# Transformer block with windowed attention, MLP and top-two mixture of experts

A Trainium2 kernel in raw Bass, and a series of changes to it. Each change is traced through the code, then its result is given.

The kernel handles one row of `x` at a time and overlaps rows: a first pass runs `start` and `attn` for row 0, and each trip i of `Fori` runs `route` and `ffn` for row i beside `attn` for row i + 1. Every operation of these passes is recorded by `op` with its engine, its kind and its waits; each kind has one semaphore, `before` names the previous row's count, and `prime` supplies that count for row 0. TensorE writes `psA` for attention, MLP and routing and `psB` for the expert layers, while ScalarE and VectorE read the banks and GpSimd splits weights and computes the norm powers. A bank of `psA` is guarded by `use`, which records its readers, and `bankwait`, which returns them to the next writer; `("bank", b)` stands for the readers left at the end of an `attn` pass. Large products are three matmuls over high and low float32r halves.

## The inputs

The reference program's inputs, by name, type and shape:

~~~text
L0_attn_x: float32 [16, 512, 256]
L0_attn_qkv_w: float32 [256, 768]
L0_attn_qkv_b: float32 [768]
L0_attn_proj_w: float32 [256, 256]
L0_attn_proj_b: float32 [256]
L0_attn_norm1_g: float32 [256]
L0_attn_norm1_b: float32 [256]
L0_attn_norm2_g: float32 [256]
L0_attn_norm2_b: float32 [256]
L0_attn_fc1_w: float32 [256, 1024]
L0_attn_fc1_b: float32 [1024]
L0_attn_fc2_w: float32 [1024, 256]
L0_attn_fc2_b: float32 [256]
L0_ffn_alpha: float32 []
L0_ffn_w_gate: float32 [256, 8]
L0_ffn_b_gate: float32 [8]
L0_ffn_W1m: float32 [256, 1024]
L0_ffn_b1m: float32 [1024]
L0_ffn_W2m: float32 [1024, 256]
L0_ffn_b2m: float32 [256]
L0_ffn_W1e: float32 [8, 256, 1024]
L0_ffn_b1e: float32 [8, 1024]
L0_ffn_W2e: float32 [8, 1024, 256]
L0_ffn_b2e: float32 [8, 256]
~~~

## The kernel

This version passes the check below. Parts that the changes do not touch are left out, as marked.

~~~python
from contextlib import ExitStack
import concourse.bass as bass
from concourse import mybir
P = 128
EPS = 1e-5
N_POOL = 22
class Plan:
    def __init__(self):
        self.ops, self.count, self.per, self.stage, self.final = [], {}, {}, None, {}
    def op(self, engine, kind, index, make, waits=(), dma=False, apart=False):
        if kind is not None:
            self.per[kind] = self.per.get(kind, 0) + (16 if dma else 1)
            assert (kind, index) not in self.count, (kind, index)
            self.count[(kind, index)] = self.per[kind]
        self.ops.append((self.stage, engine, kind, make, list(waits), 16 if dma else 1, apart))
    def emit(self, name, engine, sems, row_of, last=False):
        for stage, eng, kind, make, waits, amount, apart in self.ops:
            if eng != name or stage not in row_of:
                continue
            row = row_of[stage]
            least = {}
            for w in waits:
# ... lines 23 to 36 left out
    def __init__(self, runs):
        self.runs = runs
def before(kind, index):
    return ((kind, index), Back(1))
def beside(kind, index):
    return ((kind, index), Back(-1))
def build(nc, x, qkv_w, qkv_b, proj_w, proj_b, g1, b1, g2, b2, fc1_w, fc1_b, fc2_w, fc2_b,
          alpha, w_gate, b_gate, W1m, b1m, W2m, b2m, W1e, b1e, W2e, b2e, out):
    f32, f32r, u32 = mybir.dt.float32, mybir.dt.float32r, mybir.dt.uint32
    ALU, ACT, AX = mybir.AluOpType, mybir.ActivationFunctionType, mybir.AxisListType
    ROWS, T, D = x.shape
    HID = fc1_w.shape[1]
    E = w_gate.shape[1]
    KD, KH, NT = D // P, HID // P, T // P
    HD, RAD = 16, 7
    HS = 4
    QB = P // HS
    NB = T // QB
    KW = 48
    G = 2
    UB = NB // 2
    NP_ = UB // 2
    LEFT = 8
    ZW = LEFT + T + 26
    NCH = 3 * KH
    NX = 2 * KH
    RING = 4
    with ExitStack() as ctx:
        def sb(name, shape, dt=f32):
            return ctx.enter_context(nc.sbuf_tensor(name, shape, dt))
        def pair(name, shape):
            return [sb(f"{name}_hi", shape, f32r), sb(f"{name}_lo", shape, f32r)]
# ... lines 69 to 74 left out
        CW = KD * P + D
# ... lines 76 to 85 left out
        kT = sb("kT", [P, ZW])
        qm = sb("qm", [P, 2, UB, HS * QB])
        kb = sb("kb", [P, 2, UB, G * KW])
        vb = sb("vb", [P, NB // 2, KD * G, P])
        pr = sb("pr", [P, 2, 2, G, 4, 64])
        pT = sb("pT", [P, G, NP_, P])
        smax = sb("smax", [P, 2, UB * G])
        rinv = sb("rinv", [P, 4, 2, G, 4])
        hf = sb("hf", [P, 3, T])
        hr = pair("hr", [P, 2, T])
        ident = sb("ident", [P, P])
        band = sb("band", [P, KW])
        hmask = sb("hmask", [P, HS])
        one = sb("one", [1, 1])
        nil = sb("nil", [1, 1])
        ones = one[:, :].to_broadcast([1, P])
        keep = sb("keep", [P, 3])
        bv = sb("bv", [P, D])
        bproj = sb("bproj", [P, D])
        bfc2 = sb("bfc2", [P, D])
        b2all = sb("b2all", [E + 1, D])
        NSM = E * KH + 2 * KH + 2 * KD + 4 * KD
        small = pT[0:NSM, 0, 0, :]
        smallT = sb("smallT", [P, NSM])
# ... lines 110 to 113 left out
        st = sb("st", [P, NT, 6])
        mv = sb("mv", [P, 3, NT, 2])
        ve = sb("ve", [P, 2 * NT])
        rs = sb("rs", [P, 4 * NT])
# ... lines 118 to 124 left out
        NR = 3 * E + 3
        rrow = sb("rrow", [1, NR])
        bc = sb("bc", [P, NR])
        cb = sb("cb", [E + 1, 1])
        b1x = sb("b1x", [P, 2, KH])
        b1t = sb("b1t", [P, KH, E])
        psB = ctx.enter_context(nc.psum_tensor("psB", [P, 4, 512], f32))
        psA = ctx.enter_context(nc.psum_tensor("psA", [P, 4, 512], f32))
# ... lines 133 to 139 left out
        def three(eng, dst, a, b, start, stop):
            for n, (u, v) in enumerate(((0, 0), (0, 1), (1, 0))):
                last = eng.matmul(dst, a[u], b[v], start=start and n == 0, stop=stop and n == 2)
            return last
        freed = {b: None for b in range(4)}
        def use(bank, readers):
            freed[bank] = readers
        def bankwait(bank):
            return [(("bank", bank), Back(1))] if freed[bank] is None else list(freed[bank])
# ... lines 149 to 154 left out
            def load2(sp, row, s=s, e=e, m=m):
                ex = regs[e]
                return sp.dma_start(raw[:, s, KD * P:], W2e[bass.ds(ex, 1), m * P:(m + 1) * P, :].rearrange("a p n -> p (a n)"))
# ... lines 158 to 160 left out
        def ffn_split(n):
            s = n % RING
            free = ("down", KH + n - RING) if n >= RING else before("down", NCH - RING + n)
            op("pool", "w_hi", n, lambda g, r, s=s: g.tensor_scalar(wx[0][:, s, :], raw[:, s, :], 1.0, 0.0, ALU.mult, ALU.add),
               [(f"raw{s}", (n, 1)), free], apart=True)
            op("pool", "w_lo", n, lambda g, r, s=s: g.tensor_tensor(wx[1][:, s, :], raw[:, s, :], wx[0][:, s, :].bitcast(f32), ALU.subtract),
               [("w_hi", n)])
        def chunk_weights(m):
# ... lines 169 to 171 left out
            return ([[w[:, s, k * P:(k + 1) * P] for w in wx] for k in range(KD)], [w[:, s, KD * P:] for w in wx])
        def h_split(kinds, m, pos, fpos, up_key, src, func, bias, h_free, t_free):
            op("act", kinds[0], m, lambda a, r: a.activation(hf[:, fpos, :], src, func, bias=bias), [up_key] + t_free)
            op("act", kinds[1], m, lambda a, r: a.activation(hr[0][:, pos, :], hf[:, fpos, :], ACT.Copy),
               [(kinds[0], m)] + h_free)
            op("dve", kinds[2], m, lambda v, r: v.tensor_tensor(hr[1][:, pos, :], hf[:, fpos, :], hr[0][:, pos, :].bitcast(f32), ALU.subtract),
# ... lines 178 to 180 left out
            waits = [("z3_lo", 1)] if m == 0 else []
            if m >= KH:
                waits += [("w_lo", m - KH)]
            waits += [("gelu", m - 2)] if m >= 2 else [before("gelu", NCH - 2 + m)]
            def mm(pe, r, m=m):
                for k in range(KD):
                    last = three(pe, psB[:, m % 2, :], w1[k], [z[:, k, :] for z in z3], k == 0, k == KD - 1)
                return last
            op("pe", "up", m, mm, waits)
        SPLIT = 20
        TR3 = 32
        order = [("f", m) for m in range(SPLIT)] + [("m", m) for m in range(KH)] + [("f", m) for m in range(SPLIT, NCH)]
        def ring_free(q, depth, ffn_kind, mlp_kind):
            me, m = order[q]
            prev, n = order[q - depth]
            if me == "m":
                return [(mlp_kind, n)] if prev == "m" else [before(ffn_kind, n)]
            own = [(ffn_kind, m - depth)] if m >= depth else []
            if q < depth:
                return [before(ffn_kind, NCH - depth + q)]
            return [beside(mlp_kind, n)] + own if prev == "m" else [(ffn_kind, n)]
        def hidden_free(q):
            return ring_free(q, 2, "down", "mdown"), ring_free(q, 3, "h_lo", "mh_lo")
        def ffn_hidden(m, q):
# ... lines 205 to 208 left out
            h_free, t_free = hidden_free(q)
            h_split(("gelu", "h_hi", "h_lo"), m, q % 2, q % 3, ("up", m), psB[:, m % 2, :], ACT.Gelu_apprx_tanh, bias,
                    h_free, t_free + ([("b1x", 1)] if m == KH else []))
        def ffn_down(m, q):
# ... lines 213 to 217 left out
            def mm(pe, r, j=j, m=m):
                for i in range(NT):
                    a = [h[:, q % 2, i * P:(i + 1) * P] for h in hr]
                    last = three(pe, psB[:, 2 + i // 2, (i % 2) * D:(i % 2 + 1) * D], a, w2,
                                 j == 0 and i % 2 == 0, j == KH - 1 and i % 2 == 1)
                return last
            op("pe", "down", m, mm, waits)
            if j == KH - 1:
                for h in range(2):
                    waits = [("down", m)] + ([("acc", (f - 1, h))] if f else [("acc0", 0)])
                    c = bc[:, 3 * E + f:3 * E + f + 1]
                    sl = acc[:, 2 * h:2 * h + 2, :].rearrange("p i n -> p (i n)")
                    op("dve", "acc", (f, h), lambda v, r, h=h, c=c, sl=sl: v.scalar_tensor_tensor(
                        sl, psB[:, 2 + h, :], c, sl, ALU.mult, ALU.add), waits)
        regs = {}
        def route_load():
            def load(sp, row):
                for e in range(2):
                    regs[e] = sp.value_load(idx[0:1, e:e + 1], min_val=0, max_val=E - 1)
            op("sp", None, None, lambda sp, row: load(sp, row), [("idx", 0)], apart=True)
        def route_bcast():
            b = 1
            def mm(pe, r):
                pe.matmul(psA[:, b, 0:NR], ones, rrow[:, :], start=True, stop=True)
                return pe.matmul(psA[0:E + 1, b, 256:257], rrow[:, 2 * E:3 * E + 1], one[:, :], start=True, stop=True)
            op("pe", "route1", 0, mm, [("rrow", 6), ("bank", b)])
            op("dve", "cb", 0, lambda v, r: v.tensor_copy(cb[:, :], psA[0:E + 1, b, 256:257]),
               [("route1", 0), before("route2", 0)])
            op("dve", "bc", 0, lambda v, r: v.tensor_copy(bc[:, :], psA[:, b, 0:NR]), [before("acc", (2, 1)), before("b1x", 1)])
            for k in range(2):
                op("dve", "b1t", k, lambda v, r, k=k: v.tensor_tensor(
                    b1t[:, :, :], smallT[:, oE:oE + E * KH].rearrange("p (e c) -> p c e", e=E),
                    bc[:, k * E:(k + 1) * E].unsqueeze(1).to_broadcast([P, KH, E]), ALU.mult),
                   [("bc", 0)] + ([("b1x", 0)] if k else []))
                op("dve", "b1x", k, lambda v, r, k=k: v.tensor_reduce(b1x[:, k, :], b1t[:, :, :], AX.X, ALU.add),
                   [("b1t", k), before("gelu", NCH - 1)])
        def route_bias():
            b = 1
            op("pe", "route2", 0, lambda pe, r: pe.matmul(psA[:, b, 0:D], cb[:, :].to_broadcast([E + 1, P]), b2all[:, :], start=True, stop=True),
               [("cb", 0), ("bc", 0)])
            op("dve", "acc0", 0, lambda v, r: v.tensor_tensor(
                acc[:, :, :], sx[:, :, :], psA[:, b, 0:D].unsqueeze(1).to_broadcast([P, NT, D]), ALU.add),
               [("route2", 0), before("store", 0), ("x2", 1)])
            use(b, [before("acc0", 0)])
        def norm_before(kind, i, n):
            return before(kind, (2, i) if i is not None else 2) if n == 1 else \
                (kind, (1 - n // 2, i) if i is not None else 1 - n // 2)
        def stats(n, src, ready):
            for i in range(NT):
                op("dve", "st", (n, i), lambda v, r, i=i: v.bn_stats(st[:, i, :], src[:, i, :]),
                   (ready[i] if i < len(ready) else []) + [norm_before("mv", i, n)])
            for i in range(NT):
                op("dve", "mv", (n, i), lambda v, r, i=i, n=n: v.bn_aggr(mv[:, n, i, :], st[:, i, :]),
                   [("st", (n, i))] + ([before("rstd", n)] if i == 0 else []), apart=True)
        def power(n, adds, free):
            w = len(adds) * NT
            at = (0, 2 * NT, 3 * NT)[n]
            for j, (a_, b_) in enumerate(adds):
                op("pool", "vare", (n, j), lambda g, r, j=j, a_=a_, b_=b_: g.tensor_scalar(
                    ve[:, j * NT:(j + 1) * NT], mv[:, n, :, 1], a_, b_, ALU.mult, ALU.add),
                   [("mv", (n, NT - 1)), norm_before("rstd", None, n)], apart=True)
            op("pool", "rstd", n, lambda g, r: g.tensor_tensor(rs[:, at:at + w], ve[:, 0:w], mhalf[:, 0:w], ALU.pow),
               [("vare", (n, len(adds) - 1))] + free)
            return rs[:, at:at + w]
        def norm1_stats():
            stats(0, xin, [[("xload", 0)]])
        def norm1_power():
            power(0, [(1.0, EPS), (1.0 + EPS, EPS * EPS)], [("y", NT - 1)])
        def norm1_z():
            for i in range(NT):
                op("dve", "z", (0, i), lambda v, r, i=i: v.tensor_scalar(
                    tm[:, i, :], xin[:, i, :], mv[:, 0, i, 0:1], rs[:, NT + i:NT + i + 1], ALU.subtract, ALU.mult),
                   [("rstd", 0), ("tr3", 1)] if i == 0 else [])
        def first_norm1():
            for i in range(NT):
                op("dve", "st0", i, lambda v, r, i=i: v.bn_stats(st[:, i, :], xin[:, i, :]))
                op("dve", "mv0", i, lambda v, r, i=i: v.bn_aggr(mv[:, 0, i, :], st[:, i, :]), [("st0", i)], apart=True)
            for j, (a_, b_) in enumerate(((1.0, EPS), (1.0 + EPS, EPS * EPS))):
                op("pool", "vare0", j, lambda g, r, j=j, a_=a_, b_=b_: g.tensor_scalar(
                    ve[:, j * NT:(j + 1) * NT], mv[:, 0, :, 1], a_, b_, ALU.mult, ALU.add), [("mv0", NT - 1)], apart=True)
            op("pool", "rstd0", 0, lambda g, r: g.tensor_tensor(rs[:, 0:2 * NT], ve[:, :], mhalf[:, :], ALU.pow), [("vare0", 1)])
            for i in range(NT):
                op("dve", "z0", i, lambda v, r, i=i: v.tensor_scalar(
                    tm[:, i, :], xin[:, i, :], mv[:, 0, i, 0:1], rs[:, NT + i:NT + i + 1], ALU.subtract, ALU.mult),
                   [("rstd0", 0)] if i == 0 else [])
            op("pe", None, None, lambda pe, r: None, [("z0", NT - 1)])
        def norm1_y():
            for i in range(NT):
                op("dve", "y", i, lambda v, r, i=i: v.tensor_scalar(
# ... lines 307 to 311 left out
            def mm(pe, r):
                for i in range(NT):
                    last = pe.transpose(psA[:, bank, i * P:(i + 1) * P], tm[:, i, c * P:(c + 1) * P], ident[:, :])
                return last
            op("pe", kind, c, mm, waits + bankwait(bank))
        def split_T(kind, c, bank, src_key, gain, bias, dst, off, free, banks_reader):
# ... lines 318 to 322 left out
            op("dve", kind + "_lo", c, lambda v, r: v.tensor_tensor(
                dst[1][:, c, off:off + T], zf[:, :], dst[0][:, c, off:off + T].bitcast(f32), ALU.subtract),
               [(kind + "_hi", c)])
        def split_plain(kind, c, bank, src_key, dst, off, free, accum=None):
            op("act", kind + "_hi", c, lambda a, r: a.activation(dst[0][:, c, off:off + T], psA[:, bank, :], ACT.Identity, accum_out=accum)
               if accum is not None else a.activation(dst[0][:, c, off:off + T], psA[:, bank, :], ACT.Identity),
# ... lines 329 to 332 left out
            use(bank, [(kind + "_lo", c)])
        def tr1(c):
            transposes("tr1", c, 2 + c, [before("z", (0, NT - 1))])
            zf_free = ("t1_lo", 0) if c else before("t2_lo", 1)
            split_T("t1", c, 2 + c, ("tr1", c), smallT[:, oG1 + c:oG1 + c + 1], smallT[:, oB1 + c:oB1 + c + 1],
                    zT, LEFT, [before("mup", KH - 1)], zf_free)
        def project_qk(c, which, bank):
            col = which * D + c * P
            def mm(pe, r):
                for k in range(KD):
                    last = three(pe, psA[:, bank, :], [w[:, k, col:col + P] for w in wqkv],
                                 [z[:, k, LEFT:LEFT + T] for z in zT], k == 0, k == KD - 1)
                return last
            op("pe", "qk", (c, which), mm, [("t1_lo", 1)] + bankwait(bank))
        def keys(c):
            project_qk(c, 1, 0)
            j = KD + c
            op("act", "kT", c, lambda a, r: a.activation(
                kT[:, LEFT:LEFT + T], psA[:, 0, :], ACT.Identity, bias=smallT[:, oQK + j:oQK + j + 1]),
               [("qk", (c, 1)), ("kb", (1, 1)) if c else before("kb", (3, 1))])
            use(0, [("kT", c)])
            for th in range(2):
                u = 2 * c + th
                for g in range(G):
                    rows = slice(64 * g, 64 * g + 64)
                    first = kT[rows, LEFT - RAD + th * UB * QB:LEFT - RAD + th * UB * QB + 1]
                    win = bass.AP(first.tensor, first.offset, [first.ap[0], [QB, UB], [1, KW]])
                    op("act", "kb", (u, g), lambda a, r, th=th, g=g, rows=rows, win=win: a.activation(
                        kb[rows, th, :, g * KW:(g + 1) * KW], win, ACT.Copy),
                       [("kT", c), ("score", (u - 2, 1)) if c else before("score", (u + 2, 1))])
        q_bank = (3, 1)
        def queries(c):
            project_qk(c, 0, q_bank[c])
        def query_blocks(u):
            c, th = divmod(u, 2)
            for s in range(HS):
                op("dve", "qm", (u, s), lambda v, r, s=s: v.tensor_scalar(
                    qm[:, th, :, s * QB:(s + 1) * QB],
                    psA[:, q_bank[c], th * UB * QB:(th + 1) * UB * QB].rearrange("p (b q) -> p b q", q=QB),
                    smallT[:, oQK + c:oQK + c + 1], hmask[:, s:s + 1], ALU.add, ALU.mult),
                   [("qk", (c, 0)), ("score", (u - 2, 1)) if c else before("score", (u + 2, 1))])
            use(q_bank[c], [("qm", (u, HS - 1))])
        def values(n):
            bank = (2, 2, 2, 3)[n]
            def mm(pe, r):
                for j in range(2):
                    base = LEFT - RAD + (4 * n + j) * QB
                    for k in range(KD):
                        last = three(pe, psA[:, bank, j * D:(j + 1) * D], [z[:, k, base:base + P] for z in zT],
                                     [w[:, k, 2 * D:] for w in wqkv], k == 0, k == KD - 1)
                return last
            op("pe", "val", n, mm, [("t1_lo", 1)] + bankwait(bank))
            for j in range(2):
                i = 2 * n + j
                kc = 0 if i == 0 else 2 if i == NB // 2 - 1 else 1
                for s in range(2):
                    rows = slice(64 * s, 64 * s + 64)
                    op("dve", "vb", (i, s), lambda v, r, i=i, j=j, s=s, rows=rows, kc=kc: v.scalar_tensor_tensor(
                        vb[rows, i, :, 64 * s:64 * s + 64], bv[rows, :].rearrange("p (g n) -> p g n", n=64),
                        keep[rows, kc:kc + 1], psA[rows, bank, j * D:(j + 1) * D].rearrange("p (g n) -> p g n", n=64),
                        ALU.mult, ALU.add),
                       [("val", n), before("av", (3, 1))])
            use(bank, [("vb", (2 * n + 1, 1))])
        def place(j):
            return 2 * (j % 2) + j // 2
        def score(u, b0):
            th = u % 2
            for h in range(2):
                bank = b0 + h
                def mm(pe, r, h=h, bank=bank):
                    for j in range(4):
                        b = 4 * h + j
                        dst = psA[:, bank, 0:4 * G * KW].rearrange("p (g b k) -> p g b k", g=G, k=KW)[:, :, place(j), :]
                        last = pe.matmul(dst, qm[:, th, b, :], kb[:, th, b, :].rearrange("p (g k) -> p g k", g=G),
                                         start=True, stop=True)
                    return last
                op("pe", "score", (u, h), mm, [("qm", (u, HS - 1)), ("kb", (u, 1))] + bankwait(bank))
                op("dve", "masked", (u, h), lambda v, r, h=h, bank=bank: v.scalar_tensor_tensor(
                    pr[:, th, h, :, :, 0:KW].rearrange("p g b k -> p (g b) k"),
# ... lines 412 to 415 left out
        def unit_scores(u):
            return pr[:, u % 2, :, :, :, 0:KW].rearrange("p t g b k -> p (t g b) k")
        def shift(u):
            th, s = u % 2, unit_scores(u)
            op("dve", "smax", u, lambda v, r: v.tensor_reduce(smax[:, th, :], s, AX.X, ALU.max), [("masked", (u, 1))])
            op("dve", "shift", u, lambda v, r: v.tensor_tensor(
                s, s, smax[:, th, :].unsqueeze(2).to_broadcast([P, UB * G, KW]), ALU.subtract), [("smax", u)])
        def exp(u):
            s = unit_scores(u)
            op("act", "exp", u, lambda a, r: a.activation(s, s, ACT.Exp), [("shift", u)])
        def sums(u):
            th, s = u % 2, unit_scores(u)
            op("dve", "ssum", u, lambda v, r: v.tensor_reduce(smax[:, th, :], s, AX.X, ALU.add), [("exp", u)])
            op("dve", "rinv", u, lambda v, r: v.reciprocal(
                rinv[:, u, :, :, :].rearrange("p t g b -> p (t g b)"), smax[:, th, :]), [("ssum", u)])
        def probT(u, b0):
            th = u % 2
            for g in range(G):
                bank = b0 + g
                def mm(pe, r, g=g, bank=bank):
                    for j in range(NP_):
                        last = pe.transpose(psA[:, bank, j * P:(j + 1) * P], pr[:, th, j // 2, g, 2 * (j % 2):2 * (j % 2) + 2, :].rearrange("p b k -> p (b k)"), ident[:, :])
                    return last
                op("pe", "trp", (u, g), mm, [("exp", u)] + bankwait(bank))
                op("act", "pT", (u, g), lambda a, r, g=g, bank=bank: a.activation(
                    pT[:, g, :, :].rearrange("p j q -> p (j q)"), psA[:, bank, :], ACT.Copy),
                   [("trp", (u, g)), ("av", (u - 1, g)) if u else before("av", (3, g))])
                use(bank, [("pT", (u, g))])
        def attend(u, b0):
            c, th = divmod(u, 2)
            for g in range(G):
                bank = b0 + g
                def mm(pe, r, g=g, bank=bank):
                    for j in range(NP_):
                        last = pe.matmul(psA[:, bank, j * P:(j + 1) * P], pT[:, g, j, :],
                                         vb[:, th * NP_ + j, c * G + g, :], start=True, stop=True)
                    return last
# ... lines 453 to 464 left out
            for g in range(G):
                use(b0 + g, [("att", (u, HS - 1, P // QB - 1))])
        def attT(c, bank):
            transposes("trA", c, bank, [("att", (3, HS - 1, P // QB - 1))])
            split_plain("tA", c, bank, ("trA", c), zT, LEFT, [("val", NB // 4 - 1), ("qk", (1, 0))])
        def project(b0):
            for h in range(2):
                bank = b0 + h
                def mm(pe, r, h=h, bank=bank):
                    for j in range(2):
                        i = 2 * h + j
                        for k in range(KD):
                            last = three(pe, psA[:, bank, j * D:(j + 1) * D],
                                         [z[:, k, LEFT + i * P:LEFT + (i + 1) * P] for z in zT],
                                         [w[:, k, :] for w in wproj], k == 0, k == KD - 1)
                    return last
# ... lines 481 to 484 left out
                use(bank, [("x1", h)])
        def norm2_stats():
            stats(1, y, [[("x1", 0)], [], [("x1", 1)], []])
            power(1, [(1.0, EPS)], [before("z", (1, NT - 1))])
        def shortcut():
            op("pool", "sx", 0, lambda g, r: g.tensor_tensor(sx[:, :, :], xin[:, :, :], y[:, :, :], ALU.add),
               [("x1", 1), before("acc0", 0)])
            op("pool", "sxb", 0, lambda g, r: g.tensor_tensor(
                sx[:, :, :], sx[:, :, :], bfc2[:, :].unsqueeze(1).to_broadcast([P, NT, D]), ALU.add), [("sx", 0)])
        def norm2_apply():
            for i in range(NT):
                op("dve", "z", (1, i), lambda v, r, i=i: v.tensor_scalar(
                    tm[:, i, :], y[:, i, :], mv[:, 1, i, 0:1], rs[:, 2 * NT + i:2 * NT + i + 1], ALU.subtract, ALU.mult),
                   [("rstd", 1), ("trA", 1)] if i == 0 else [])
        def tr2(c, bank):
            transposes("tr2", c, bank, [("z", (1, NT - 1))])
            split_T("t2", c, bank, ("tr2", c), smallT[:, oG2 + c:oG2 + c + 1], smallT[:, oB2 + c:oB2 + c + 1],
                    zT, LEFT, [("proj", 1)], ("t2_lo", 0) if c else ("t1_lo", 1))
        def mlp_up(m):
            def mm(pe, r):
                for k in range(KD):
                    last = three(pe, psA[:, m % 2, :], [w[:, k, m * P:(m + 1) * P] for w in wf1],
                                 [z[:, k, LEFT:LEFT + T] for z in zT], k == 0, k == KD - 1)
                return last
# ... lines 509 to 514 left out
        def mlp_down(m, q):
            def mm(pe, r):
                for i in range(NT):
                    a = [h[:, q % 2, i * P:(i + 1) * P] for h in hr]
                    last = three(pe, psA[:, 2 + i // 2, (i % 2) * D:(i % 2 + 1) * D], a, [w[:, m, :] for w in wf2],
                                 m == 0 and i % 2 == 0, m == KH - 1 and i % 2 == 1)
                return last
            op("pe", "mdown", m, mm, [("mh_lo", m)] + (bankwait(2) + bankwait(3) if m == 0 else []))
            if m == KH - 1:
                for h in range(2):
                    sl = sx[:, 2 * h:2 * h + 2, :].rearrange("p i n -> p (i n)")
                    op("dve", "x2", h, lambda v, r, h=h, sl=sl: v.tensor_tensor(sl, sl, psA[:, 2 + h, :], ALU.add),
                       [("mdown", KH - 1), ("sxb", 0)])
                    use(2 + h, [("x2", h)])
        def xload():
            op("sp", "xload", 0, lambda sp, r: sp.dma_start(
                xin[:, :, :], x[bass.ds((r + 1) % ROWS, 1), :, :].rearrange("a (i p) n -> p (a i) n", p=P)),
               [("sx", 0), ("y", NT - 1)], dma=True)
        def norm3_stats():
            stats(2, sx, [[("x2", 0)], [], [("x2", 1)], []])
            power(2, [(1.0, EPS)], [before("z", (2, NT - 1))])
        def norm3_apply():
            for i in range(NT):
                op("dve", "z", (2, i), lambda v, r, i=i: v.tensor_scalar(
                    tm[:, i, :], sx[:, i, :], mv[:, 2, i, 0:1], rs[:, 3 * NT + i:3 * NT + i + 1], ALU.subtract, ALU.mult),
                   [("rstd", 2), ("tr2", 1)] if i == 0 else [])
        def tr3(c, bank):
            transposes("tr3", c, bank, [("z", (2, NT - 1))])
            split_plain("z3", c, bank, ("tr3", c), z3, 0, [before("up", NCH - 1), before("router", 0)], msum[:, c:c + 1])
        def router(bank):
            def mm(pe, r):
                for k in range(KD):
                    last = pe.matmul(psA[0:1, bank, 0:E], msum[:, k:k + 1], wg[:, k, :], start=k == 0, stop=k == KD - 1)
                return last
            op("pe", "router", 0, mm, [("z3_hi", 1)] + bankwait(bank))
            use(bank, [("lg", 0)])
            op("dve", "lg", 0, lambda v, r: v.scalar_tensor_tensor(
                lg[:, :], psA[0:1, bank, 0:E], 1.0 / T, bg[:, :], ALU.mult, ALU.add), [("router", 0)])
            op("dve", "m8", 0, lambda v, r: v.max(m8[:, :], lg[:, :]), [("lg", 0)], apart=True)
            op("dve", "idx", 0, lambda v, r: v.max_index(idx[:, :], m8[:, :], lg[:, :]), [("m8", 0), before(f"raw{RING - 1}", (NX - 1, 1))], apart=True)
        def route_row():
            op("dve", "tw", 0, lambda v, r: v.tensor_tensor(tw[:, 0:1], m8[:, 0:1], m8[:, 1:2], ALU.subtract), [("m8", 0)])
            op("act", "tanh", 0, lambda a, r: a.activation(tw[:, 1:2], tw[:, 0:1], ACT.Tanh, scale=0.5), [("tw", 0)])
            op("dve", "idf", 0, lambda v, r: v.tensor_copy(idf[:, :], idx[:, 0:2]), [("idx", 0)])
            for k in range(2):
                op("dve", "rrow", k, lambda v, r, k=k: v.tensor_scalar(
                    rrow[:, k * E:(k + 1) * E], iota[:, :], idf[:, k:k + 1], None, ALU.is_equal),
                   [("idf", 0), before("route1", 0)])
            for k in range(2):
                op("dve", "rrow", 2 + k, lambda v, r, k=k: v.tensor_scalar(
                    tw[:, 2 + k:3 + k], tw[:, 1:2], 0.5 - k, 0.5, ALU.mult, ALU.add), [("tanh", 0)])
            op("dve", "rrow", 4, lambda v, r: v.tensor_scalar(
                rrow[:, 3 * E + 1:3 * E + 3], tw[:, 2:4], al[:, 1:2], None, ALU.mult), [("rrow", 3)])
            op("dve", "rrow", 5, lambda v, r: v.tensor_scalar(
                rrow[:, 2 * E:3 * E], rrow[:, 0:E], rrow[:, 3 * E + 1:3 * E + 2], None, ALU.mult), [("rrow", 4)])
            op("dve", "rrow", 6, lambda v, r: v.scalar_tensor_tensor(
                rrow[:, 2 * E:3 * E], rrow[:, E:2 * E], rrow[:, 3 * E + 2:3 * E + 3], rrow[:, 2 * E:3 * E], ALU.mult, ALU.add),
               [("rrow", 5)])
        pieces = []
        qkv_v = qkv_w.rearrange("(k p) n -> p k n", p=P)
        for k in range(KD):
            for h in range(2):
                c = slice(h * 3 * D // 2, (h + 1) * 3 * D // 2)
                pieces.append((qkv_v[:, k, c], [w[:, k, c] for w in wqkv], None))
        pieces.append((proj_w.rearrange("(k p) n -> p k n", p=P), [w[:, :, :] for w in wproj], KD))
        def first_layer(w, dst):
# ... lines 581 to 601 left out
        start_steps = []
        def weights(a, b):
            def f():
                for n in range(a, b):
                    s = n % RING
                    _, dst, _ = pieces[n]
                    op("sp", f"praw{s}", n, lambda sp, r, n=n: sp.dma_start(raw_piece(n), pieces[n][0]),
                       [("p_lo", n - RING)] if n >= RING else [], dma=True)
                    op("act", "p_hi", n, lambda a, r, n=n, dst=dst: a.activation(dst[0], raw_piece(n), ACT.Copy), [(f"praw{s}", n)])
                    op("dve", "p_lo", n, lambda v, r, n=n, dst=dst: v.tensor_tensor(
                        dst[1], raw_piece(n), dst[0].bitcast(f32), ALU.subtract), [("p_hi", n)])
            start_steps.append(f)
            return f
        def ready(n):
            def f():
                op("pe", None, None, lambda pe, r: None, [("p_lo", n - 1)])
            start_steps.append(f)
            return f
        def table(n, func):
            return lambda: op("act", "table", n, lambda a, r: a.activation(nil[:, :], one[:, :], func),
                              [("table", n - 1) if n else before("table", 2)])
        def both(f, *args):
            return lambda: [f(*a) for a in args]
        GELU_TANH = ACT.Gelu_apprx_tanh
        steps = {
            -1: [table(0, GELU_TANH), route_load, weights(0, 4), both(tr1, (0,))],
            0: [both(tr1, (1,)), route_row],
            1: [ready(4), both(keys, (0,)), weights(4, 6)],
            2: [route_bcast, both(queries, (0,)), both(query_blocks, (0,))],
            3: [both(query_blocks, (1,)), both(values, (0,)), weights(6, 8)],
            4: [norm1_y, route_bias, both(score, (0, 0)), both(shift, (0,)), both(values, (1,))],
            5: [both(score, (1, 0)), both(shift, (1,)), weights(8, 10)],
            6: [both(exp, (0,), (1,)), both(keys, (1,)), both(queries, (1,)), both(query_blocks, (2,)), both(sums, (0,))],
            7: [both(query_blocks, (3,)), both(values, (2,)), both(probT, (0, 0))],
            8: [both(values, (3,)), both(sums, (1,)), weights(10, 12)],
            9: [both(attend, (0, 2)), both(probT, (1, 0)), both(score, (2, 0))],
            10: [both(shift, (2,)), both(attend, (1, 2)), both(score, (3, 0)), both(shift, (3,)), both(exp, (2,), (3,)), weights(12, 13)],
            11: [both(sums, (2,)), both(probT, (2, 0)), both(sums, (3,))],
            12: [both(attend, (2, 2)), both(probT, (3, 0))],
            13: [both(attend, (3, 2))],
            14: [both(attT, (0, 0), (1, 1)), ready(5)],
            15: [both(project, (2,)), norm2_stats],
            16: [norm2_apply, table(1, ACT.Gelu)],
            17: [both(tr2, (0, 0), (1, 1)), ready(13)],
            SPLIT: [shortcut],
            SPLIT + 3: [xload, weights(13, 17)],
            SPLIT + 5: [weights(17, 21)],
            SPLIT + 6: [norm1_stats, norm1_power],
            SPLIT + 7: [table(2, GELU_TANH)],
            SPLIT + 9: [norm3_stats],
            SPLIT + 10: [norm3_apply],
            TR3: [both(tr3, (0, 0), (1, 1)), norm1_z],
            TR3 + 1: [both(router, (0,))],
        }
        route_steps = (route_load, route_row, route_bcast, route_bias)
        def run_steps(s):
            for f in steps.get(s, ()):
                p.stage = "route" if f in route_steps else "start" if f in start_steps else "attn"
                f()
        p.stage = "start"
        first_norm1()
        run_steps(-1)
        loads = 0
        for q in range(len(order) + 2):
            if q < len(order):
                kind, m = order[q]
                if kind == "f":
# ... lines 669 to 696 left out
        sems = {k: ctx.enter_context(nc.semaphore(f"s_{k}")) for k in p.per}
        start = {k: ctx.enter_context(nc.semaphore(f"c_{k}")) for k in
                 ("x", "small", "rows", "pool", "dve", "smallT", "smallP")}
        p.idle = ctx.enter_context(nc.semaphore("c_idle"))
        def prime(engine, name):
            for k in p.per:
                if any(o[1] == name and o[2] == k for o in p.ops):
                    engine.sem_inc(sems[k], p.per[k])
        def runs(engine, name):
            p.emit(name, engine, sems, {"start": 0, "attn": 0})
            with engine.Fori(0, ROWS - 1) as i:
                p.emit(name, engine, sems, {"route": i, "ffn": i, "attn": i + 1})
            p.emit(name, engine, sems, {"route": ROWS - 1, "ffn": ROWS - 1}, last=True)
        block = ctx.enter_context(nc.Block())
        @block.sync
        def _(sp):
            prime(sp, "sp")
            sp.dma_start(xin[:, :, :], x[0, :, :].rearrange("(i p) n -> p i n", p=P)).then_inc(start["x"], 16)
            rows = [(b1e.rearrange("e (c p) -> (e c) p", p=P), oE, E * KH), (b1m.rearrange("(c p) -> c p", p=P), oM, KH),
                    (fc1_b.rearrange("(c p) -> c p", p=P), oF, KH), (qkv_b.rearrange("(c p) -> c p", p=P)[0:2 * KD, :], oQK, 2 * KD),
                    (g1.rearrange("(c p) -> c p", p=P), oG1, KD), (b1.rearrange("(c p) -> c p", p=P), oB1, KD),
                    (g2.rearrange("(c p) -> c p", p=P), oG2, KD), (b2.rearrange("(c p) -> c p", p=P), oB2, KD)]
            for src, at, n in rows:
                sp.dma_start(small[at:at + n, :], src).then_inc(start["small"], 16)
            row = lambda a: a.rearrange("(o n) -> o n", o=1)
            for src, dst in ((qkv_b[2 * D:3 * D], bv), (proj_b, bproj), (fc2_b, bfc2)):
                sp.dma_start(dst[:, :], row(src).to_broadcast([P, D])).then_inc(start["rows"], 16)
            sp.dma_start(b2all[0:E, :], b2e).then_inc(start["rows"], 16)
            sp.dma_start(b2all[E:E + 1, :], row(b2m)).then_inc(start["rows"], 16)
            sp.dma_start(wg[:, :, :], w_gate.rearrange("(k p) e -> p k e", p=P)).then_inc(start["rows"], 16)
            sp.dma_start(bg[:, :], row(b_gate)).then_inc(start["rows"], 16)
            sp.dma_start(al[:, 0:1], row(alpha)).then_inc(start["rows"], 16)
            sp.wait_ge(start["smallT"], 1)
            runs(sp, "sp")
            sp.wait_ge(sems["store"], (ROWS + 1) * p.per["store"])
        @block.gpsimd
        def _(g):
            prime(g, "pool")
            n = 0
            def link(ins):
                nonlocal n
                n += 1
                ins.then_inc(start["pool"], 1)
                g.wait_ge(start["pool"], n)
            link(g.memset(ident[:, :], 0.0))
            link(g.affine_select(out=ident[:, :], in_=ident[:, :], compare_op=ALU.not_equal, fill=1.0, base=0,
                                 pattern=[[-1, P]], channel_multiplier=1))
            link(g.memset(mhalf[:, :], -0.5))
            link(g.memset(band[:, :], 0.0))
            for h in range(HS):
                v = band[QB * h:QB * h + QB, :]
                link(g.affine_select(out=v, in_=v, compare_op=ALU.is_ge, fill=-1e30, base=0, pattern=[[1, KW]], channel_multiplier=-1))
                link(g.affine_select(out=v, in_=v, compare_op=ALU.is_ge, fill=-1e30, base=2 * RAD, pattern=[[-1, KW]], channel_multiplier=1))
            link(g.memset(hmask[:, :], 1.0))
            for h in range(2):
                v = hmask[64 * h:64 * h + 64, :]
                link(g.affine_select(out=v, in_=v, compare_op=ALU.is_ge, fill=0.0, base=0, pattern=[[-HD, HS]], channel_multiplier=1))
                link(g.affine_select(out=v, in_=v, compare_op=ALU.is_ge, fill=0.0, base=HD - 1, pattern=[[HD, HS]], channel_multiplier=-1))
            link(g.memset(keep[:, :], 1.0))
            link(g.affine_select(out=keep[:, 0:1], in_=keep[:, 0:1], compare_op=ALU.is_ge, fill=0.0, base=-RAD, pattern=[[0, 1]], channel_multiplier=1))
            link(g.affine_select(out=keep[:, 2:3], in_=keep[:, 2:3], compare_op=ALU.is_ge, fill=0.0, base=64 + QB + RAD - 1, pattern=[[0, 1]], channel_multiplier=-1))
            link(g.memset(one[:, :], 1.0))
            link(g.iota(iota[:, :], pattern=[[1, E]], base=0, channel_multiplier=0, allow_small_or_imprecise_dtypes=True))
            g.wait_ge(start["rows"], 16 * 8)
            runs(g, "pool")
            assert n == N_POOL, n
        @block.vector
        def _(v):
            prime(v, "dve")
            zeros = [kT[:, 0:LEFT], kT[:, LEFT + T:ZW], kb[:, :, :, :], pr[:, :, :, :, :, :], vb[:, :, :, :]]
            for z in zT:
                zeros += [z[:, :, 0:LEFT].bitcast(f32), z[:, :, LEFT + T:ZW].bitcast(f32)]
            for z in zeros:
                v.memset(z, 0.0).then_inc(start["dve"], 1)
            v.wait_ge(start["rows"], 16 * 8)
            v.tensor_scalar(rrow[:, 3 * E:3 * E + 1], al[:, 0:1], 0.1, 1.0, ALU.max, ALU.min).then_inc(start["dve"], 1)
            v.wait_ge(start["dve"], len(zeros) + 1)
            v.tensor_scalar(al[:, 1:2], rrow[:, 3 * E:3 * E + 1], -1.0, 1.0, ALU.mult, ALU.add).then_inc(start["dve"], 1)
            v.wait_ge(start["dve"], len(zeros) + 2)
            v.wait_ge(start["smallP"], 1)
            v.tensor_copy(smallT[:, :], psA[:, 0, 0:NSM]).then_inc(start["smallT"], 1)
            v.wait_ge(start["smallT"], 1)
            v.wait_ge(start["x"], 16)
            v.wait_ge(start["pool"], N_POOL)
            runs(v, "dve")
        @block.scalar
        def _(a):
            prime(a, "act")
            a.wait_ge(start["smallT"], 1)
            a.wait_ge(start["pool"], N_POOL)
            a.wait_ge(start["dve"], len(zT) * 2 + 5)
            runs(a, "act")
        @block.tensor
        def _(pe):
            prime(pe, "pe")
            pe.wait_ge(start["small"], 16 * 8)
            pe.wait_ge(start["pool"], N_POOL)
            pe.transpose(psA[:, 0, 0:NSM], small[:, :], ident[0:NSM, 0:NSM]).then_inc(start["smallP"], 1)
            pe.wait_ge(start["smallT"], 1)
            pe.wait_ge(start["rows"], 16 * 8)
            runs(pe, "pe")
_INS = ['L0_attn_x', 'L0_attn_qkv_w', 'L0_attn_qkv_b', 'L0_attn_proj_w', 'L0_attn_proj_b', 'L0_attn_norm1_g',
# ... lines 799 to 801 left out
def kernel(**inputs):
# ... lines 803 to 807 left out
    for name in _INS:
# ... lines 809 to 812 left out
        args.append(nc.dram_tensor("in_" + name, a.shape, mybir.dt.from_np(a.dtype), kind="ExternalInput").ap())
    shape = arrays["in_L0_attn_x"].shape
    args.append(nc.dram_tensor("out_x", shape, mybir.dt.float32, kind="ExternalOutput").ap())
# ... lines 816 to 819 left out
~~~

## The check

Each version is built for the chip and then run in the instruction-level simulator with its race detector on. The run must end, and the outputs must be finite and agree with the reference within bounds. A version can fail by a data race (a PSUM bank conflict among them), a semaphore race, a deadlock, NaN or inf, wrong values, a read of memory that it has not written, or a refusal by the build. The simulator fills memory that was never written with NaN and refuses most reads of bytes that still belong to an earlier tile.

## Change 1, to the kernel above

~~~diff
--- before.py
+++ after.py
@@ -236,7 +236,7 @@
                     regs[e] = sp.value_load(idx[0:1, e:e + 1], min_val=0, max_val=E - 1)
             op("sp", None, None, lambda sp, row: load(sp, row), [("idx", 0)], apart=True)
         def route_bcast():
-            b = 1
+            b = 0
             def mm(pe, r):
                 pe.matmul(psA[:, b, 0:NR], ones, rrow[:, :], start=True, stop=True)
                 return pe.matmul(psA[0:E + 1, b, 256:257], rrow[:, 2 * E:3 * E + 1], one[:, :], start=True, stop=True)
@@ -244,6 +244,7 @@
             op("dve", "cb", 0, lambda v, r: v.tensor_copy(cb[:, :], psA[0:E + 1, b, 256:257]),
                [("route1", 0), before("route2", 0)])
             op("dve", "bc", 0, lambda v, r: v.tensor_copy(bc[:, :], psA[:, b, 0:NR]), [before("acc", (2, 1)), before("b1x", 1)])
+            use(b, [before("bc", 0)])
             for k in range(2):
                 op("dve", "b1t", k, lambda v, r, k=k: v.tensor_tensor(
                     b1t[:, :, :], smallT[:, oE:oE + E * KH].rearrange("p (e c) -> p c e", e=E),
@@ -252,9 +253,9 @@
                 op("dve", "b1x", k, lambda v, r, k=k: v.tensor_reduce(b1x[:, k, :], b1t[:, :, :], AX.X, ALU.add),
                    [("b1t", k), before("gelu", NCH - 1)])
         def route_bias():
-            b = 1
+            b = 3
             op("pe", "route2", 0, lambda pe, r: pe.matmul(psA[:, b, 0:D], cb[:, :].to_broadcast([E + 1, P]), b2all[:, :], start=True, stop=True),
-               [("cb", 0), ("bc", 0)])
+               [("cb", 0), ("bank", b)])
             op("dve", "acc0", 0, lambda v, r: v.tensor_tensor(
                 acc[:, :, :], sx[:, :, :], psA[:, b, 0:D].unsqueeze(1).to_broadcast([P, NT, D]), ALU.add),
                [("route2", 0), before("store", 0), ("x2", 1)])
@@ -360,20 +361,19 @@
                     op("act", "kb", (u, g), lambda a, r, th=th, g=g, rows=rows, win=win: a.activation(
                         kb[rows, th, :, g * KW:(g + 1) * KW], win, ACT.Copy),
                        [("kT", c), ("score", (u - 2, 1)) if c else before("score", (u + 2, 1))])
-        q_bank = (3, 1)
         def queries(c):
-            project_qk(c, 0, q_bank[c])
+            project_qk(c, 0, 1)
         def query_blocks(u):
             c, th = divmod(u, 2)
             for s in range(HS):
                 op("dve", "qm", (u, s), lambda v, r, s=s: v.tensor_scalar(
                     qm[:, th, :, s * QB:(s + 1) * QB],
-                    psA[:, q_bank[c], th * UB * QB:(th + 1) * UB * QB].rearrange("p (b q) -> p b q", q=QB),
+                    psA[:, 1, th * UB * QB:(th + 1) * UB * QB].rearrange("p (b q) -> p b q", q=QB),
                     smallT[:, oQK + c:oQK + c + 1], hmask[:, s:s + 1], ALU.add, ALU.mult),
                    [("qk", (c, 0)), ("score", (u - 2, 1)) if c else before("score", (u + 2, 1))])
-            use(q_bank[c], [("qm", (u, HS - 1))])
+            use(1, [("qm", (u, HS - 1))])
         def values(n):
-            bank = (2, 2, 2, 3)[n]
+            bank = 2 + n % 2
             def mm(pe, r):
                 for j in range(2):
                     base = LEFT - RAD + (4 * n + j) * QB
~~~

The change moves `route1` to `psA` bank 0 and `route2` to bank 3, runs both `queries` calls through bank 1, and alternates `values` between banks 2 and 3. Two things are to be checked: whether `route1` writes bank 0 only after the `kT` read of the `keys(0)` result, and whether `route2` writes bank 3 only after the `tr1` result there has been read.

In step 1 `keys(0)` makes PE write `qk` into bank 0, and ScalarE's `kT` reads all 512 columns after `("qk", (c, 1))`. Step 2 opens with `route_bcast`, so `route1` follows on PE. Its waits are `[("rrow", 6), ("bank", b)]`. The `route` stage runs row i beside `attn` row i + 1, so `("bank", 0)` names the last reader of `attn` row i, `lg` of `router`. The `rrow` chain goes back through `tanh` to `m8`, also of row i. Neither covers `kT` of row i + 1, and `use(0, [("kT", c)])` is not consulted.

`route2` in step 4 takes bank 3 after `tr1(1)`. PE has already passed the `qk` wait on `("t1_lo", 1)`, the last step of that split, so this place holds.

At bank 0, PE completes `qk`, waits only for `rrow` and `lg`, and can write columns 0 to `NR` - 1 before `kT` has read. The Trainium skill's PSUM page makes a PE write against a ScalarE read in one bank and quadrant a collision; the keys can be overwritten too. This is a data race.

Verdict: it fails with a data race.

Result: the version failed with a data race.

~~~text
PsumBankConflict: PSUM bank conflict (core 0): Activation READ(psA) and the earlier PE WRITE(psA) both use PSUM bank 4, partitions 0-31, and nothing orders them: the earlier instruction is PE instruction #416 and engine Activation is only synchronized with PE instructions through #397. Two engines may not access one 2048-byte PSUM bank within the same 32-partition quadrant at the same time, reads included and whether or not their bytes overlap (here partitions 0-127 on PE and 0-127 on Activation): the bank is one single-ported RAM per partition and the hardware does not arbitrate. On trn2 the NEFF runs to completion and NRT reports TRAINIUM_NC_ERROR_TYPE_PSUM_COLLISION (NRT_EXEC_COMPLETED_WITH_ERR, code 1004), a colliding read can return corrupted data and a colliding Activation or DVE write is mostly dropped; measured for every pairing of a PE write, an Activation read or write and a DVE read or write in one block, clean across quadrants and across banks. Order the two with a semaphore wait, or put them on different banks. (neuron-cc's scheduler fences such pairs, in a pass concourse does not run; Tile serializes the accesses to each PSUM bank.)
[cut]
~~~

## Change 2, to the kernel above

~~~diff
--- before.py
+++ after.py
@@ -236,7 +236,7 @@
                     regs[e] = sp.value_load(idx[0:1, e:e + 1], min_val=0, max_val=E - 1)
             op("sp", None, None, lambda sp, row: load(sp, row), [("idx", 0)], apart=True)
         def route_bcast():
-            b = 1
+            b = 0
             def mm(pe, r):
                 pe.matmul(psA[:, b, 0:NR], ones, rrow[:, :], start=True, stop=True)
                 return pe.matmul(psA[0:E + 1, b, 256:257], rrow[:, 2 * E:3 * E + 1], one[:, :], start=True, stop=True)
@@ -244,6 +244,7 @@
             op("dve", "cb", 0, lambda v, r: v.tensor_copy(cb[:, :], psA[0:E + 1, b, 256:257]),
                [("route1", 0), before("route2", 0)])
             op("dve", "bc", 0, lambda v, r: v.tensor_copy(bc[:, :], psA[:, b, 0:NR]), [before("acc", (2, 1)), before("b1x", 1)])
+            use(b, [before("bc", 0)])
             for k in range(2):
                 op("dve", "b1t", k, lambda v, r, k=k: v.tensor_tensor(
                     b1t[:, :, :], smallT[:, oE:oE + E * KH].rearrange("p (e c) -> p c e", e=E),
@@ -360,20 +361,19 @@
                     op("act", "kb", (u, g), lambda a, r, th=th, g=g, rows=rows, win=win: a.activation(
                         kb[rows, th, :, g * KW:(g + 1) * KW], win, ACT.Copy),
                        [("kT", c), ("score", (u - 2, 1)) if c else before("score", (u + 2, 1))])
-        q_bank = (3, 1)
         def queries(c):
-            project_qk(c, 0, q_bank[c])
+            project_qk(c, 0, 1)
         def query_blocks(u):
             c, th = divmod(u, 2)
             for s in range(HS):
                 op("dve", "qm", (u, s), lambda v, r, s=s: v.tensor_scalar(
                     qm[:, th, :, s * QB:(s + 1) * QB],
-                    psA[:, q_bank[c], th * UB * QB:(th + 1) * UB * QB].rearrange("p (b q) -> p b q", q=QB),
+                    psA[:, 1, th * UB * QB:(th + 1) * UB * QB].rearrange("p (b q) -> p b q", q=QB),
                     smallT[:, oQK + c:oQK + c + 1], hmask[:, s:s + 1], ALU.add, ALU.mult),
                    [("qk", (c, 0)), ("score", (u - 2, 1)) if c else before("score", (u + 2, 1))])
-            use(q_bank[c], [("qm", (u, HS - 1))])
+            use(1, [("qm", (u, HS - 1))])
         def values(n):
-            bank = (2, 2, 2, 3)[n]
+            bank = 2 + n % 2
             def mm(pe, r):
                 for j in range(2):
                     base = LEFT - RAD + (4 * n + j) * QB
~~~

The change moves `route1` to `psA` bank 0, leaves `route2` in bank 1, runs both `queries` calls through bank 1, and alternates `values` between banks 2 and 3. Two things are to be checked: whether `route1` writes bank 0 only after `kT` has read the `keys(0)` result, and whether `route2` writes bank 1 only after the `qm` reads of the `queries(0)` result.

`keys(0)` fills bank 0 in step 1 for `kT`, of `attn` row i + 1; `route1` in step 2 waits for `("rrow", 6)` and `("bank", b)`, both of row i, so that read is uncovered. `route2` in step 4 waits for `("cb", 0), ("bc", 0)`, and `bc` stands on VectorE ahead of the `qm` reads of bank 1, so they are uncovered too. Both are faults, but `route` operations start inside `Fori`, and the pass `{"start": 0, "attn": 0}` runs first.

That pass meets a third one. `query_blocks(1)` reads columns 256 to 511 of bank 1 and records `use(1, [("qm", (u, HS - 1))])` with `u` = 1. In step 4 `route_bias` replaces the entry by `use(b, [before("acc0", 0)])`. `score(0, 0)` then writes bank 1 for `h` = 1, waiting for `qm` (0, 3), `kb` (0, 1) and that entry.

For row 0 the earlier `acc0` is the count from `prime`. The four `qm` operations of unit 1 come after `qm` (0, 3), so PE may write bank 1 while VectorE still reads it: a data race.

Verdict: it fails with a data race.

Result: the version failed with a data race.

~~~text
PsumBankConflict: PSUM bank conflict (core 0): PE WRITE(psA) and the earlier DVE READ(psA) both use PSUM bank 5, partitions 0-31, and nothing orders them: the earlier instruction is DVE instruction #40 and engine PE is only synchronized with DVE instructions through #36. Two engines may not access one 2048-byte PSUM bank within the same 32-partition quadrant at the same time, reads included and whether or not their bytes overlap (here partitions 0-127 on DVE and 0-127 on PE): the bank is one single-ported RAM per partition and the hardware does not arbitrate. On trn2 the NEFF runs to completion and NRT reports TRAINIUM_NC_ERROR_TYPE_PSUM_COLLISION (NRT_EXEC_COMPLETED_WITH_ERR, code 1004), a colliding read can return corrupted data and a colliding Activation or DVE write is mostly dropped; measured for every pairing of a PE write, an Activation read or write and a DVE read or write in one block, clean across quadrants and across banks. Order the two with a semaphore wait, or put them on different banks. (neuron-cc's scheduler fences such pairs, in a pass concourse does not run; Tile serializes the accesses to each PSUM bank.)
[cut]
~~~

## Change 3, to the kernel above

~~~diff
--- before.py
+++ after.py
@@ -97,7 +97,6 @@
         band = sb("band", [P, KW])
         hmask = sb("hmask", [P, HS])
         one = sb("one", [1, 1])
-        nil = sb("nil", [1, 1])
         ones = one[:, :].to_broadcast([1, P])
         keep = sb("keep", [P, 3])
         bv = sb("bv", [P, D])
@@ -187,8 +186,8 @@
                     last = three(pe, psB[:, m % 2, :], w1[k], [z[:, k, :] for z in z3], k == 0, k == KD - 1)
                 return last
             op("pe", "up", m, mm, waits)
-        SPLIT = 20
-        TR3 = 32
+        SPLIT = 19
+        TR3 = 31
         order = [("f", m) for m in range(SPLIT)] + [("m", m) for m in range(KH)] + [("f", m) for m in range(SPLIT, NCH)]
         def ring_free(q, depth, ffn_kind, mlp_kind):
             me, m = order[q]
@@ -236,7 +235,7 @@
                     regs[e] = sp.value_load(idx[0:1, e:e + 1], min_val=0, max_val=E - 1)
             op("sp", None, None, lambda sp, row: load(sp, row), [("idx", 0)], apart=True)
         def route_bcast():
-            b = 1
+            b = 0
             def mm(pe, r):
                 pe.matmul(psA[:, b, 0:NR], ones, rrow[:, :], start=True, stop=True)
                 return pe.matmul(psA[0:E + 1, b, 256:257], rrow[:, 2 * E:3 * E + 1], one[:, :], start=True, stop=True)
@@ -244,6 +243,7 @@
             op("dve", "cb", 0, lambda v, r: v.tensor_copy(cb[:, :], psA[0:E + 1, b, 256:257]),
                [("route1", 0), before("route2", 0)])
             op("dve", "bc", 0, lambda v, r: v.tensor_copy(bc[:, :], psA[:, b, 0:NR]), [before("acc", (2, 1)), before("b1x", 1)])
+            use(b, [before("bc", 0)])
             for k in range(2):
                 op("dve", "b1t", k, lambda v, r, k=k: v.tensor_tensor(
                     b1t[:, :, :], smallT[:, oE:oE + E * KH].rearrange("p (e c) -> p c e", e=E),
@@ -252,9 +252,9 @@
                 op("dve", "b1x", k, lambda v, r, k=k: v.tensor_reduce(b1x[:, k, :], b1t[:, :, :], AX.X, ALU.add),
                    [("b1t", k), before("gelu", NCH - 1)])
         def route_bias():
-            b = 1
+            b = 3
             op("pe", "route2", 0, lambda pe, r: pe.matmul(psA[:, b, 0:D], cb[:, :].to_broadcast([E + 1, P]), b2all[:, :], start=True, stop=True),
-               [("cb", 0), ("bc", 0)])
+               [("cb", 0), ("bank", b)])
             op("dve", "acc0", 0, lambda v, r: v.tensor_tensor(
                 acc[:, :, :], sx[:, :, :], psA[:, b, 0:D].unsqueeze(1).to_broadcast([P, NT, D]), ALU.add),
                [("route2", 0), before("store", 0), ("x2", 1)])
@@ -360,20 +360,19 @@
                     op("act", "kb", (u, g), lambda a, r, th=th, g=g, rows=rows, win=win: a.activation(
                         kb[rows, th, :, g * KW:(g + 1) * KW], win, ACT.Copy),
                        [("kT", c), ("score", (u - 2, 1)) if c else before("score", (u + 2, 1))])
-        q_bank = (3, 1)
         def queries(c):
-            project_qk(c, 0, q_bank[c])
+            project_qk(c, 0, 1)
         def query_blocks(u):
             c, th = divmod(u, 2)
             for s in range(HS):
                 op("dve", "qm", (u, s), lambda v, r, s=s: v.tensor_scalar(
                     qm[:, th, :, s * QB:(s + 1) * QB],
-                    psA[:, q_bank[c], th * UB * QB:(th + 1) * UB * QB].rearrange("p (b q) -> p b q", q=QB),
+                    psA[:, 1, th * UB * QB:(th + 1) * UB * QB].rearrange("p (b q) -> p b q", q=QB),
                     smallT[:, oQK + c:oQK + c + 1], hmask[:, s:s + 1], ALU.add, ALU.mult),
                    [("qk", (c, 0)), ("score", (u - 2, 1)) if c else before("score", (u + 2, 1))])
-            use(q_bank[c], [("qm", (u, HS - 1))])
+            use(1, [("qm", (u, HS - 1))])
         def values(n):
-            bank = (2, 2, 2, 3)[n]
+            bank = 2 + n % 2
             def mm(pe, r):
                 for j in range(2):
                     base = LEFT - RAD + (4 * n + j) * QB
@@ -617,19 +616,15 @@
                 op("pe", None, None, lambda pe, r: None, [("p_lo", n - 1)])
             start_steps.append(f)
             return f
-        def table(n, func):
-            return lambda: op("act", "table", n, lambda a, r: a.activation(nil[:, :], one[:, :], func),
-                              [("table", n - 1) if n else before("table", 2)])
         def both(f, *args):
             return lambda: [f(*a) for a in args]
-        GELU_TANH = ACT.Gelu_apprx_tanh
         steps = {
-            -1: [table(0, GELU_TANH), route_load, weights(0, 4), both(tr1, (0,))],
-            0: [both(tr1, (1,)), route_row],
-            1: [ready(4), both(keys, (0,)), weights(4, 6)],
-            2: [route_bcast, both(queries, (0,)), both(query_blocks, (0,))],
-            3: [both(query_blocks, (1,)), both(values, (0,)), weights(6, 8)],
-            4: [norm1_y, route_bias, both(score, (0, 0)), both(shift, (0,)), both(values, (1,))],
+            -1: [route_load, weights(0, 4), both(tr1, (0,), (1,))],
+            0: [route_row],
+            1: [route_bcast, ready(4), both(keys, (0,)), weights(4, 6)],
+            2: [both(queries, (0,)), both(query_blocks, (0,), (1,))],
+            3: [norm1_y, route_bias, both(values, (0,)), weights(6, 8)],
+            4: [both(score, (0, 0)), both(shift, (0,)), both(values, (1,))],
             5: [both(score, (1, 0)), both(shift, (1,)), weights(8, 10)],
             6: [both(exp, (0,), (1,)), both(keys, (1,)), both(queries, (1,)), both(query_blocks, (2,)), both(sums, (0,))],
             7: [both(query_blocks, (3,)), both(values, (2,)), both(probT, (0, 0))],
@@ -641,13 +636,12 @@
             13: [both(attend, (3, 2))],
             14: [both(attT, (0, 0), (1, 1)), ready(5)],
             15: [both(project, (2,)), norm2_stats],
-            16: [norm2_apply, table(1, ACT.Gelu)],
+            16: [norm2_apply],
             17: [both(tr2, (0, 0), (1, 1)), ready(13)],
             SPLIT: [shortcut],
             SPLIT + 3: [xload, weights(13, 17)],
             SPLIT + 5: [weights(17, 21)],
             SPLIT + 6: [norm1_stats, norm1_power],
-            SPLIT + 7: [table(2, GELU_TANH)],
             SPLIT + 9: [norm3_stats],
             SPLIT + 10: [norm3_apply],
             TR3: [both(tr3, (0, 0), (1, 1)), norm1_z],
@@ -783,7 +777,6 @@
         def _(a):
             prime(a, "act")
             a.wait_ge(start["smallT"], 1)
-            a.wait_ge(start["pool"], N_POOL)
             a.wait_ge(start["dve"], len(zT) * 2 + 5)
             runs(a, "act")
         @block.tensor
~~~

The change reassigns `psA` banks, reorders the early steps with `route_bcast` ahead of `keys(0)`, lowers `SPLIT` and `TR3` by one, and removes the `table` activations and ScalarE's wait on `start["pool"]`. Two things are to be checked: whether `route1` and `route2` write banks 0 and 3 only after those banks' earlier readers, and whether ScalarE reads nothing GpSimd initialises without another ordering wait.

`route_bcast` opens step 1, and the row's only earlier `psA` work is `tr1`, in banks 2 and 3. So `("bank", 0)`, which is `lg` of row i, is the last reader of bank 0. The `qk` of `keys(0)` then waits for `before("bc", 0)`, and `cb` stands ahead of `bc` on VectorE, whose queue is strict FIFO by the Trainium skill's PSUM page. `route2` in step 3 writes bank 3: `("bank", b)` covers `x2`, and PE has already waited for `("t1_lo", 1)` in `keys(0)`, which covers `tr1(1)`. `values(1)` waits for `acc0` before reusing the bank. Bank 1 keeps `qm` (1, 3) as its recorded reader, so `score(0, 0)` waits for it.

On ScalarE, `one` was the input of `table`, which is gone. PE executes `pe.wait_ge(start["pool"], N_POOL)`, all 22 steps, before the transpose that raises `smallP`. VectorE waits for `smallP` before the copy that raises `smallT`, and ScalarE still waits for `smallT`. Every GpSimd constant is finished before its first operation, so both places hold.

Verdict: it passes the check.

Result: the version passed the check.

## Change 4, to the kernel above

~~~diff
--- before.py
+++ after.py
@@ -244,6 +244,7 @@
             op("dve", "cb", 0, lambda v, r: v.tensor_copy(cb[:, :], psA[0:E + 1, b, 256:257]),
                [("route1", 0), before("route2", 0)])
             op("dve", "bc", 0, lambda v, r: v.tensor_copy(bc[:, :], psA[:, b, 0:NR]), [before("acc", (2, 1)), before("b1x", 1)])
+            use(b, [before("bc", 0)])
             for k in range(2):
                 op("dve", "b1t", k, lambda v, r, k=k: v.tensor_tensor(
                     b1t[:, :, :], smallT[:, oE:oE + E * KH].rearrange("p (e c) -> p c e", e=E),
@@ -252,9 +253,9 @@
                 op("dve", "b1x", k, lambda v, r, k=k: v.tensor_reduce(b1x[:, k, :], b1t[:, :, :], AX.X, ALU.add),
                    [("b1t", k), before("gelu", NCH - 1)])
         def route_bias():
-            b = 1
+            b = 3
             op("pe", "route2", 0, lambda pe, r: pe.matmul(psA[:, b, 0:D], cb[:, :].to_broadcast([E + 1, P]), b2all[:, :], start=True, stop=True),
-               [("cb", 0), ("bc", 0)])
+               [("cb", 0), ("bank", b)])
             op("dve", "acc0", 0, lambda v, r: v.tensor_tensor(
                 acc[:, :, :], sx[:, :, :], psA[:, b, 0:D].unsqueeze(1).to_broadcast([P, NT, D]), ALU.add),
                [("route2", 0), before("store", 0), ("x2", 1)])
@@ -360,20 +361,19 @@
                     op("act", "kb", (u, g), lambda a, r, th=th, g=g, rows=rows, win=win: a.activation(
                         kb[rows, th, :, g * KW:(g + 1) * KW], win, ACT.Copy),
                        [("kT", c), ("score", (u - 2, 1)) if c else before("score", (u + 2, 1))])
-        q_bank = (3, 1)
         def queries(c):
-            project_qk(c, 0, q_bank[c])
+            project_qk(c, 0, 1)
         def query_blocks(u):
             c, th = divmod(u, 2)
             for s in range(HS):
                 op("dve", "qm", (u, s), lambda v, r, s=s: v.tensor_scalar(
                     qm[:, th, :, s * QB:(s + 1) * QB],
-                    psA[:, q_bank[c], th * UB * QB:(th + 1) * UB * QB].rearrange("p (b q) -> p b q", q=QB),
+                    psA[:, 1, th * UB * QB:(th + 1) * UB * QB].rearrange("p (b q) -> p b q", q=QB),
                     smallT[:, oQK + c:oQK + c + 1], hmask[:, s:s + 1], ALU.add, ALU.mult),
                    [("qk", (c, 0)), ("score", (u - 2, 1)) if c else before("score", (u + 2, 1))])
-            use(q_bank[c], [("qm", (u, HS - 1))])
+            use(1, [("qm", (u, HS - 1))])
         def values(n):
-            bank = (2, 2, 2, 3)[n]
+            bank = 2 + n % 2
             def mm(pe, r):
                 for j in range(2):
                     base = LEFT - RAD + (4 * n + j) * QB
~~~

The change moves `route2` to `psA` bank 3, keeps `route1` in bank 1 with its release recorded, runs both `queries` calls through bank 1, and alternates `values` between banks 2 and 3. Two things are to be checked: whether `queries(0)` writes bank 1 only after `cb` and `bc` have read it, and whether `route2` writes bank 3 only after the `tr1` result there has been read.

In step 2 `route1` writes bank 1 after `("bank", b)`, the `z3_lo` left by row i; `tr1` and `keys(0)` have used only banks 2, 3 and 0. `cb` waits for `("route1", 0)`, and `bc` comes behind it on VectorE, whose queue is strict FIFO by the Trainium skill's PSUM page. `use(b, [before("bc", 0)])` is recorded before `queries(0)` is traced, so its `bankwait(1)` returns that entry: in `attn` row i + 1 it is `bc` of row i, the one just issued. For row 0 there is no `route1`, and `prime` meets the count.

`route2` in step 4 writes bank 3. `("bank", b)` covers `x2` 1 of row i. `tr1(1)` wrote the bank in step 0, and PE waited for `("t1_lo", 1)`, the end of that split, in the `qk` of step 1. `values(1)` comes later and waits for `before("acc0", 0)`.

Because `route_bias` records its reader on bank 3, bank 1 still holds `qm` (1, 3), and `score(0, 0)` waits for it. Each of these writers follows the bank's last reader.

Verdict: it passes the check.

Result: the version passed the check.
